# A change to a kernel

A Trainium2 kernel in Tile for eight cores. Each change is traced through the code before it is run; then its result is given, and at the end why.

## The inputs

From the reference program:

~~~python
kernel_name = 'mk_flamingo_gated_d1_seqx_r2_88a314'
~~~

The reference program's inputs, by name, type and shape, before any split over the cores:

~~~text
x: bfloat16 [4, 2048, 512]
ctx_1024: bfloat16 [4, 128, 512]
g_xattn: bfloat16 [1]
g_ffn: bfloat16 [1]
L0_xattn_Wq: bfloat16 [512, 512]
L0_xattn_bq: bfloat16 [512]
L0_xattn_Wk: bfloat16 [512, 512]
L0_xattn_bk: bfloat16 [512]
L0_xattn_Wv: bfloat16 [512, 512]
L0_xattn_bv: bfloat16 [512]
L0_ffn_Wr: bfloat16 [512, 8]
L0_ffn_br: bfloat16 [8]
L0_ffn_W1: bfloat16 [8, 512, 2048]
L0_ffn_b1: bfloat16 [8, 2048]
L0_ffn_W2: bfloat16 [8, 2048, 512]
L0_ffn_b2: bfloat16 [8, 512]
~~~

## The kernel

This version passes the check below.

~~~python
import contextlib
import concourse.bass as bass
from concourse import mybir
from concourse.libnrt import (
    PhysicalAddress,
    get_dma_mask_from_physical,
    logical_to_physical_core_id,
)
from concourse.masks import make_identity
BF = mybir.dt.bfloat16
F32 = mybir.dt.float32
U32 = mybir.dt.uint32
AF = mybir.ActivationFunctionType
ALU = mybir.AluOpType
AX = mybir.AxisListType
ET = mybir.EngineType
P = 128
D = 512
KT = D // P
F = 2048
FT = F // P
T = 8
CTX = 128
E = 8
EPS = 1e-5
def input_shard_spec():
    return {
        "x": (("core_a", "core_b"), "hbm", None),
        "ctx_1024": (("core_a", "core_b"), None, None),
    }
def rank0_of(arm):
    rank = arm.logical % 8
    dst = logical_to_physical_core_id(arm.logical - rank, arm.node_id_4 & 1, trn_type="TRN2")
    pa = PhysicalAddress.from_phys(dst, node_id=arm.node_id_4)
    mask = get_dma_mask_from_physical(arm.pa.phys, dst)
    return rank, pa, mask
def kernel(tc, ins, outs):
    nc = tc.nc
    x_in = ins["x"][0, :, :].rearrange("(t p) d -> t p d", p=P)
    out_v = outs[0][:, :, :].rearrange("b (h t p) d -> t p (b h) d", h=2, p=P)
    W1 = ins["L0_ffn_W1"]
    W2 = ins["L0_ffn_W2"]
    groups = [list(range(8))]
    with (
        tc.sbuf_pool(name="w", bufs=1) as wp,
        tc.sbuf_pool(name="st", bufs=4) as sp,
        tc.psum_pool(name="ps", bufs=1) as pp,
        contextlib.ExitStack() as es,
    ):
        att = contextlib.ExitStack()
        ap = att.enter_context(tc.sbuf_pool(name="att", bufs=1))
        ctx_sb = wp.tile([P, D], BF, name="ctx_sb")
        wk = ap.tile([P, KT, D], BF, name="wk")
        wq = ap.tile([P, KT, D], BF, name="wq")
        wv = ap.tile([P, KT, D], BF, name="wv")
        xs = [wp.tile([P, 4, D], BF, name=f"x{t}") for t in range(2)]
        w1 = [wp.tile([P, KT, 512], BF, name=f"w1_{c}") for c in range(4)]
        w2 = [wp.tile([P, 4, D], BF, name=f"w2_{c}") for c in range(4)]
        land = [wp.tile([P, 8, D], BF, name=f"land{t}") for t in range(T)]
        peer = wp.tile([1, E], F32, name="peer")
        cc = es.enter_context(
            tc.collective(replica_groups=groups, sems=T + 1, shared_outs=[peer[:]] + [l[:] for l in land])
        )
        nc.sync.dma_start(ctx_sb[:], ins["ctx_1024"][0])
        nc.sync.dma_start(wk[:], ins["L0_xattn_Wk"].rearrange("(k p) h -> p k h", p=P))
        for j in range(2):
            nc.scalar.dma_start(xs[j][:], x_in[4 * j : 4 * j + 4].rearrange("t p d -> p t d"))
        nc.sync.dma_start(wq[:], ins["L0_xattn_Wq"].rearrange("(k p) h -> p k h", p=P))
        nc.sync.dma_start(wv[:], ins["L0_xattn_Wv"].rearrange("(k p) h -> p k h", p=P))
        bq_sb = wp.tile([P, KT], BF, name="bq_sb")
        nc.gpsimd.dma_start(bq_sb[:], ins["L0_xattn_bq"].rearrange("(k p) -> p k", p=P), allow_slow_non_contiguous=True)
        g_bc = wp.tile([P, 2], BF, name="g_bc")
        nc.gpsimd.dma_start(g_bc[:, 0:1], ins["g_xattn"].rearrange("(o d) -> o d", o=1).broadcast_to([P, 1]))
        nc.gpsimd.dma_start(g_bc[:, 1:2], ins["g_ffn"].rearrange("(o d) -> o d", o=1).broadcast_to([P, 1]))
        bv_bc = wp.tile([P, D], BF, name="bv_bc")
        nc.gpsimd.dma_start(bv_bc[:], ins["L0_xattn_bv"].rearrange("(o d) -> o d", o=1).broadcast_to([P, D]))
        b1_raw = wp.tile([P, P], BF, name="b1_raw")
        nc.sync.dma_start(b1_raw[:], ins["L0_ffn_b1"].rearrange("e (t f) -> (e t) f", f=P))
        wr_bf = wp.tile([P, KT, E], BF, name="wr_bf")
        nc.sync.dma_start(wr_bf[:], ins["L0_ffn_Wr"].rearrange("(k p) e -> p k e", p=P))
        br_bf = wp.tile([1, E], BF, name="br_bf")
        nc.sync.dma_start(br_bf[:], ins["L0_ffn_br"].rearrange("(o e) -> o e", o=1))
        ident = wp.tile([P, P], BF, name="ident")
        make_identity(nc, ident[:])
        ones = wp.tile([P, 1], BF, name="ones")
        nc.vector.memset(ones[:], 1.0)
        mhalf = wp.tile([P, 8], F32, name="mhalf")
        nc.vector.memset(mhalf[:], -0.5)
        sel = wp.tile([P, P], BF, name="sel")
        nc.vector.memset(sel[:], 0.0)
        nc.vector.memset(sel[0:1, :], 1.0)
        nc.vector.memset(sel[32:33, :], 1.0)
        tg = wp.tile([P, 2], F32, name="tg")
        nc.scalar.activation(tg[:], g_bc[:], AF.Tanh)
        tgx = wp.tile([P, 1], F32, name="tgx")
        nc.vector.tensor_scalar(tgx[:], tg[:, 0:1], float(1.0 / D**0.5), None, ALU.mult)
        wr = wp.tile([P, KT, E], F32, name="wr")
        nc.vector.tensor_copy(wr[:], wr_bf[:])
        def evict(i, out, in_):
            if i % 2:
                nc.vector.tensor_copy(out, in_)
            else:
                nc.scalar.copy(out, in_)
        warm = ap.tile([P, 512], BF, name="warm")
        nc.vector.memset(warm[:], 0.0)
        wps = pp.tile([P, 512], F32, name="wps", tag="mm", bufs=4)
        for i in range(10):
            nc.tensor.matmul(wps[:], warm[:, 0:P], warm[:], start=True, stop=True)
        ctxT = wp.tile([P, KT, CTX], BF, name="ctxT")
        tp = pp.tile([P, KT, P], BF, name="tp", tag="tp", bufs=2)
        for k in range(KT):
            nc.tensor.transpose(tp[:, k], ctx_sb[:, k * P : (k + 1) * P], ident[:])
        evict(0, ctxT[:], tp[:])
        bqe = ap.tile([P, KT, P], BF, name="bqe")
        nc.gpsimd.memset(bqe[:], 0.0)
        nc.gpsimd.tensor_copy(bqe[:, :, 0:1], bq_sb[:].unsqueeze(2))
        nc.gpsimd.tensor_copy(bqe[:, :, 32:33], bq_sb[:].unsqueeze(2))
        k0t = ap.tile([P, KT, CTX], BF, name="k0t")
        kps = pp.tile([P, KT, CTX], F32, name="kps", tag="mm", bufs=4)
        for h in range(KT):
            for k in range(KT):
                nc.tensor.matmul(kps[:, h], wk[:, k, h * P : (h + 1) * P], ctxT[:, k], start=(k == 0), stop=(k == KT - 1))
        evict(1, k0t[:], kps[:])
        wqT = ap.tile([P, KT, D], BF, name="wqT")
        for h in range(KT):
            tp = pp.tile([P, KT, P], BF, name="tp", tag="tp", bufs=2)
            for k in range(KT):
                nc.tensor.transpose(tp[:, k], wq[:, k, h * P : (h + 1) * P], ident[:])
            evict(h, wqT[:, h], tp[:].rearrange("p k c -> p (k c)"))
        a_sb = wp.tile([P, KT, CTX], BF, name="a_sb")
        aps = pp.tile([P, KT, CTX], F32, name="aps", tag="mm", bufs=4)
        for k in range(KT):
            for h in range(KT):
                nc.tensor.matmul(aps[:, k], wqT[:, h, k * P : (k + 1) * P], k0t[:, h], start=(h == 0), stop=(h == KT - 1))
        evict(0, a_sb[:], aps[:])
        sbp = pp.tile([P, CTX], F32, name="sbp", tag="s", bufs=1)
        for h in range(KT):
            nc.tensor.matmul(sbp[:], bqe[:, h], k0t[:, h], start=(h == 0), stop=(h == KT - 1))
        sb = wp.tile([P, CTX], BF, name="sb")
        nc.vector.tensor_copy(sb[:], sbp[:])
        nc.vector.tensor_tensor(sb[32:64, :], sbp[32:64, :], sb[32:64, :], ALU.subtract)
        v_sb = wp.tile([P, D], BF, name="v_sb")
        vps = pp.tile([P, D], F32, name="vps", tag="mm", bufs=4)
        for k in range(KT):
            nc.tensor.matmul(vps[:], ctxT[:, k], wv[:, k], start=(k == 0), stop=(k == KT - 1))
        vtmp = ap.tile([P, D], F32, name="vtmp")
        nc.vector.tensor_tensor(vtmp[:], vps[:], bv_bc[:], ALU.add)
        nc.vector.tensor_scalar(v_sb[:], vtmp[:], tgx[:], None, ALU.mult)
        b1T = wp.tile([P, E, FT], F32, name="b1T")
        tp = pp.tile([P, KT, P], BF, name="tp", tag="tp", bufs=2)
        nc.tensor.transpose(tp[:, 0], b1_raw[:], ident[:])
        nc.vector.tensor_copy(b1T[:].rearrange("p e t -> p (e t)"), tp[:, 0])
        def rstd(mv, n):
            ve = sp.tile([P, n], F32, name="ve")
            nc.vector.tensor_scalar(ve[:], mv[:, :, 1], EPS, None, ALU.add)
            rs = sp.tile([P, n], F32, name="rs")
            nc.gpsimd.tensor_tensor(rs[:], ve[:], mhalf[:, 0:n], ALU.pow)
            return rs
        n1T = [ap.tile([P, KT, P], BF, name=f"n1T{t}") for t in range(T)]
        for g in range(4):
            mv = sp.tile([P, 2, 2], F32, name="mv")
            for i in range(2):
                t = 2 * g + i
                st = sp.tile([P, 6], F32, name="st")
                nc.vector.bn_stats(st[:], xs[t // 4][:, t % 4])
                nc.vector.bn_aggr(mv[:, i], st[:])
            rs = rstd(mv, 2)
            for i in range(2):
                t = 2 * g + i
                n1 = ap.tile([P, D], BF, name="n1", bufs=4)
                nc.vector.tensor_scalar(
                    n1[:], xs[t // 4][:, t % 4], mv[:, i, 0:1], rs[:, i : i + 1], ALU.subtract, ALU.mult
                )
                tp = pp.tile([P, KT, P], BF, name="tp", tag="tp", bufs=2)
                for k in range(KT):
                    nc.tensor.transpose(tp[:, k], n1[:, k * P : (k + 1) * P], ident[:])
                nc.scalar.copy(n1T[t][:], tp[:])
        gps = pp.tile([P, 16], F32, name="gps", tag="g", bufs=1)
        n2T = [wp.tile([P, KT, 512], BF, name=f"n2T{c}") for c in range(2)]
        x1 = [wp.tile([P, D], F32, name=f"x1_{t}") for t in range(T)]
        n2 = [wp.tile([P, D], BF, name=f"n2_{t}") for t in range(T)]
        pT = []
        for g in range(2):
            s = pp.tile([P, 4, CTX], F32, name="s", tag="s", bufs=1)
            for i in range(4):
                t = 4 * g + i
                for k in range(KT):
                    nc.tensor.matmul(s[:, i], n1T[t][:, k], a_sb[:, k], start=(k == 0), stop=False)
                nc.tensor.matmul(s[:, i], sel[:], sb[:], start=False, stop=True)
            nm = sp.tile([P, 4], F32, name="nm")
            nc.vector.tensor_reduce(nm[:], s[:], AX.X, ALU.max, negate=True)
            pr = ap.tile([P, 4, CTX], F32, name="pr", bufs=2)
            sm = sp.tile([P, 4], F32, name="sm")
            for i in range(4):
                nc.scalar.activation(pr[:, i], s[:, i], AF.Exp, bias=nm[:, i : i + 1], accum_out=sm[:, i : i + 1])
            rsm = sp.tile([P, 4], F32, name="rsm")
            nc.vector.reciprocal(rsm[:], sm[:])
            pn = ap.tile([P, 4, CTX], BF, name="pn", bufs=2)
            nc.vector.tensor_tensor(pn[:], pr[:], rsm[:].unsqueeze(2).broadcast_to([P, 4, CTX]), ALU.mult)
            tp = pp.tile([P, KT, P], BF, name="tp", tag="tp", bufs=2)
            for i in range(4):
                nc.tensor.transpose(tp[:, i], pn[:, i], ident[:])
            pTg = ap.tile([P, 4, P], BF, name="pT", bufs=2)
            nc.vector.tensor_copy(pTg[:], tp[:])
            pT.append(pTg)
        for g in range(4):
            mv = sp.tile([P, 2, 2], F32, name="mv")
            for i in range(2):
                t = 2 * g + i
                o = pp.tile([P, D], F32, name="o", tag="mm", bufs=4)
                nc.tensor.matmul(o[:], ident[:], xs[t // 4][:, t % 4], start=True, stop=False)
                nc.tensor.matmul(o[:], pT[t // 4][:, t % 4], v_sb[:], start=False, stop=True)
                nc.scalar.copy(x1[t][:], o[:])
                st = sp.tile([P, 6], F32, name="st")
                nc.vector.bn_stats(st[:], o[:])
                nc.vector.bn_aggr(mv[:, i], st[:])
            rs = rstd(mv, 2)
            for i in range(2):
                t = 2 * g + i
                nc.vector.tensor_scalar(
                    n2[t][:], x1[t][:], mv[:, i, 0:1], rs[:, i : i + 1], ALU.subtract, ALU.mult
                )
                for k in range(KT):
                    nc.tensor.matmul(
                        gps[:, k : k + 1],
                        n2[t][:, k * P : (k + 1) * P],
                        ones[:],
                        start=(t == 0 and k == 0),
                        stop=(t == T - 1 and k == KT - 1),
                        skip_group_check=True,
                    )
        gsum = wp.tile([P, KT], F32, name="gsum")
        nc.vector.tensor_copy(gsum[:], gps[:, 0:KT])
        lps = pp.tile([P, 16], F32, name="lps", tag="g", bufs=1)
        for k in range(KT):
            nc.tensor.matmul(lps[0:1, 0:E], gsum[:, k : k + 1], wr[:, k], start=(k == 0), stop=(k == KT - 1))
        mine = wp.tile([1, E], F32, name="mine")
        nc.vector.tensor_copy(mine[:], lps[0:1, 0:E])
        got = cc.sems[T]
        for arm in tc.SwitchCoreId([ET.Pool], n=128):
            to = PhysicalAddress(arm.pa.node_id, arm.pa.rid, arm.pa.pnc ^ 1)
            cc.remote_dma(
                peer[:], mine[:], remote_sem=got, pid=to.pnc, routing_id=to.rid, dma_engine_mask=1
            )
        cc.wait_inc(got, 1, acquire=[peer[:]])
        for t in range(T):
            tp = pp.tile([P, KT, P], BF, name="tp", tag="tp", bufs=2)
            for k in range(KT):
                nc.tensor.transpose(tp[:, k], n2[t][:, k * P : (k + 1) * P], ident[:])
            evict(t, n2T[t // 4][:, :, (t % 4) * P : (t % 4 + 1) * P], tp[:])
        att.close()
        fp = es.enter_context(tc.sbuf_pool(name="ffn", bufs=1, reuse_waits="tile"))
        lg = wp.tile([1, E], F32, name="lg")
        nc.vector.tensor_tensor(lg[:], mine[:], peer[:], ALU.add)
        nc.vector.scalar_tensor_tensor(lg[:], lg[:], 1.0 / 2048, br_bf[:], ALU.mult, ALU.add)
        mx = wp.tile([1, 8], F32, name="mx")
        ix = wp.tile([1, 8], U32, name="ix")
        nc.vector.max(mx[:], lg[:])
        nc.vector.max_index(ix[:], mx[:], lg[:])
        e_sp = nc.sync.value_load(ix[0:1, 0:1], min_val=0, max_val=E - 1)
        e_pool = nc.gpsimd.value_load(ix[0:1, 0:1], min_val=0, max_val=E - 1)
        for c in range(4):
            nc.sync.dma_start(
                w1[c][:],
                W1[bass.ds(e_sp, 1), :, c * 512 : (c + 1) * 512].rearrange("o (k p) f -> p (o k) f", p=P),
            )
        for c in range(4):
            nc.sync.dma_start(
                w2[c][:],
                W2[bass.ds(e_sp, 1), c * 512 : (c + 1) * 512, :].rearrange("o (k p) f -> p (o k) f", p=P),
            )
        b2_bc = fp.tile([P, D], BF, name="b2_bc")
        nc.sync.dma_start(b2_bc[:], ins["L0_ffn_b2"][bass.ds(e_sp, 1), :].broadcast_to([P, D]))
        b1 = wp.tile([P, FT], F32, name="b1")
        nc.gpsimd.tensor_copy(b1[:], b1T[:, bass.ds(e_pool, 1), :].rearrange("p o t -> p (o t)"))
        tb2 = fp.tile([P, D], F32, name="tb2")
        nc.gpsimd.tensor_scalar(tb2[:], b2_bc[:], tg[:, 1:2], None, ALU.mult)
        for t in range(T):
            nc.gpsimd.tensor_tensor(x1[t][:], x1[t][:], tb2[:], ALU.add)
        if True:
            for c in range(2):
                hT = [fp.tile([P, 512], BF, name=f"hT{f}") for f in range(FT)]
                for f in range(FT):
                    ps = pp.tile([P, 512], F32, name="h", tag="mm", bufs=4)
                    for k in range(KT):
                        nc.tensor.matmul(
                            ps[:],
                            w1[f // 4][:, k, (f % 4) * P : (f % 4 + 1) * P],
                            n2T[c][:, k],
                            start=(k == 0),
                            stop=(k == KT - 1),
                        )
                    if f % 2:
                        nc.vector.tensor_scalar(hT[f][:], ps[:], b1[:, f : f + 1], 0.0, ALU.add, ALU.max)
                    else:
                        nc.scalar.activation(hT[f][:], ps[:], AF.Relu, bias=b1[:, f : f + 1])
                for tt in range(4):
                    t = c * 4 + tt
                    ps = pp.tile([P, 512], F32, name="y", tag="mm", bufs=4)
                    for f in range(FT):
                        nc.tensor.matmul(
                            ps[:],
                            hT[f][:, tt * P : (tt + 1) * P],
                            w2[f // 4][:, f % 4],
                            start=(f == 0),
                            stop=(f == FT - 1),
                        )
                    ot = fp.tile([P, D], BF, name=f"ot{t}")
                    nc.vector.scalar_tensor_tensor(ot[:], ps[:], tg[:, 1:2], x1[t][:], ALU.mult, ALU.add)
                    recv = cc.sems[t]
                    for arm in tc.SwitchCoreId([ET.Pool, ET.SP], n=256):
                        rank, pa, mask = rank0_of(arm)
                        if rank:
                            cc.remote_dma(
                                land[t][:, rank], ot[:], remote_sem=recv, pid=pa.pnc, routing_id=pa.rid, dma_engine_mask=mask
                            )
                        else:
                            nc.sync.dma_start(out_v[t, :, 0], ot[:])
                            cc.wait_inc(recv, 80, acquire=[land[t][:]])
                            nc.sync.dma_start(out_v[t, :, 1:8], land[t][:, 1:8])
~~~

## The check

Each version is built for the chip and then run in the instruction-level simulator with its race detector on. The run must end, and the outputs must be finite and agree with the reference within bounds. A version can fail by a data race, a semaphore race, a deadlock, NaN or inf, wrong values, a read of memory that it has not written, or a refusal by the build. The simulator fills memory that was never written with NaN and refuses most reads of bytes that still belong to an earlier tile. Tile gives a tile its slot at its first write; tiles of one tag take their slots in the order in which the code first writes them, while other ready work may be reordered; a deadlock over slots is found when the kernel is built. The race detector takes semaphore waits and drains, with what follows from them, as order. Queue order serves between TensorE's matmuls and transposes, except in the row-tile case below; on another engine it does not order a compute instruction's write after an earlier compute instruction's read, whatever the distance. It also counts as data races, when nothing orders them, two engines on one PSUM bank and 32-partition quadrant, reads included; two matmuls from different row tiles of one tiling mode into one bank and quadrant; and two Pool instructions in which different Q7 cores both read or both write the same 16 partitions, the cores being counted from each operand's start partition. A wait on an engine's compute instruction covers its earlier compute instructions. Most reads of SBUF or PSUM bytes last written under another tensor's name are refused, padding included.

## Change 1, to the kernel above

~~~diff
--- before.py
+++ after.py
@@ -6,7 +6,6 @@
     get_dma_mask_from_physical,
     logical_to_physical_core_id,
 )
-from concourse.masks import make_identity
 BF = mybir.dt.bfloat16
 F32 = mybir.dt.float32
 U32 = mybir.dt.uint32
@@ -23,6 +22,7 @@
 CTX = 128
 E = 8
 EPS = 1e-5
+PRE = 256
 def input_shard_spec():
     return {
         "x": (("core_a", "core_b"), "hbm", None),
@@ -49,177 +49,201 @@
     ):
         att = contextlib.ExitStack()
         ap = att.enter_context(tc.sbuf_pool(name="att", bufs=1))
-        ctx_sb = wp.tile([P, D], BF, name="ctx_sb")
+        ctx_sb = ap.tile([P, D], BF, name="ctx_sb")
         wk = ap.tile([P, KT, D], BF, name="wk")
         wq = ap.tile([P, KT, D], BF, name="wq")
         wv = ap.tile([P, KT, D], BF, name="wv")
-        xs = [wp.tile([P, 4, D], BF, name=f"x{t}") for t in range(2)]
+        xs = [ap.tile([P, 2, D], BF, name=f"x{t}") for t in range(4)]
         w1 = [wp.tile([P, KT, 512], BF, name=f"w1_{c}") for c in range(4)]
         w2 = [wp.tile([P, 4, D], BF, name=f"w2_{c}") for c in range(4)]
-        land = [wp.tile([P, 8, D], BF, name=f"land{t}") for t in range(T)]
+        w1p = wp.tile([P, E, KT, PRE], BF, name="w1p")
+        land = [wp.tile([P, 7, D], BF, name=f"land{t}") for t in range(T)]
         peer = wp.tile([1, E], F32, name="peer")
+        ident = wp.tile([P, P], BF, name="ident")
+        bqe = ap.tile([P, KT, P], BF, name="bqe")
+        warm = ap.tile([P, 512], BF, name="warm")
+        ones = wp.tile([P, 1], BF, name="ones")
+        sel = wp.tile([P, P], BF, name="sel")
+        mhalf = wp.tile([P, 1], F32, name="mhalf")
+        dummy = wp.tile([P, 1], F32, name="dummy")
+        bq_sb = wp.tile([P, KT], BF, name="bq_sb")
+        g_bc = wp.tile([P, 2], BF, name="g_bc")
+        bv_bc = ap.tile([P, D], BF, name="bv_bc")
+        b1_raw = ap.tile([P, P], BF, name="b1_raw")
+        wr_bf = ap.tile([P, KT, E], BF, name="wr_bf")
+        br_bf = wp.tile([1, E], BF, name="br_bf")
+        tg = wp.tile([P, 2], F32, name="tg")
+        tgx = wp.tile([P, 1], F32, name="tgx")
+        wr = wp.tile([P, KT, E], F32, name="wr")
+        brh = wp.tile([1, E], F32, name="brh")
+        bvt = ap.tile([P, D], F32, name="bvt")
+        ctxT = ap.tile([P, KT, CTX], BF, name="ctxT")
+        k0t = ap.tile([P, KT, CTX], BF, name="k0t")
+        wqT = [ap.tile([P, KT, P], BF, name=f"wqT{k}") for k in range(KT)]
+        a_sb = ap.tile([P, KT, CTX], BF, name="a_sb")
+        sb = ap.tile([P, CTX], BF, name="sb")
+        v_sb = ap.tile([P, D], BF, name="v_sb")
+        b1T = wp.tile([P, E, FT], F32, name="b1T")
+        n1T = [ap.tile([P, KT, P], BF, name=f"n1T{t}") for t in range(T)]
+        n2T = [wp.tile([P, KT, 512], BF, name=f"n2T{c}") for c in range(2)]
+        x1 = [wp.tile([P, D], F32, name=f"x1_{t}") for t in range(T)]
+        n2 = [ap.tile([P, D], BF, name=f"n2_{t}") for t in range(T)]
+        gsum = wp.tile([P, KT], F32, name="gsum")
+        mine = wp.tile([1, E], F32, name="mine")
+        man = contextlib.ExitStack()
+        man.enter_context(tc.manual_schedule())
+        nc.gpsimd.memset(ident[:], 0.0)
+        nc.gpsimd.affine_select(
+            out=ident[:], in_=ident[:], compare_op=ALU.not_equal, fill=1.0, base=0, pattern=[[-1, P]], channel_multiplier=1
+        )
         cc = es.enter_context(
             tc.collective(replica_groups=groups, sems=T + 1, shared_outs=[peer[:]] + [l[:] for l in land])
         )
+        nc.gpsimd.memset(bqe[:], 0.0)
+        def xsl(t):
+            return xs[t // 2][:, t % 2]
+        for j in range(4):
+            nc.scalar.dma_start(xs[j][:], x_in[2 * j : 2 * j + 2].rearrange("t p d -> p t d"))
         nc.sync.dma_start(ctx_sb[:], ins["ctx_1024"][0])
         nc.sync.dma_start(wk[:], ins["L0_xattn_Wk"].rearrange("(k p) h -> p k h", p=P))
-        for j in range(2):
-            nc.scalar.dma_start(xs[j][:], x_in[4 * j : 4 * j + 4].rearrange("t p d -> p t d"))
+        nc.sync.dma_start(bq_sb[:], ins["L0_xattn_bq"].rearrange("(k p) -> p k", p=P), allow_slow_non_contiguous=True)
         nc.sync.dma_start(wq[:], ins["L0_xattn_Wq"].rearrange("(k p) h -> p k h", p=P))
+        nc.sync.dma_start(g_bc[:, 0:1], ins["g_xattn"].rearrange("(o d) -> o d", o=1).broadcast_to([P, 1]))
+        nc.sync.dma_start(g_bc[:, 1:2], ins["g_ffn"].rearrange("(o d) -> o d", o=1).broadcast_to([P, 1]))
         nc.sync.dma_start(wv[:], ins["L0_xattn_Wv"].rearrange("(k p) h -> p k h", p=P))
-        bq_sb = wp.tile([P, KT], BF, name="bq_sb")
-        nc.gpsimd.dma_start(bq_sb[:], ins["L0_xattn_bq"].rearrange("(k p) -> p k", p=P), allow_slow_non_contiguous=True)
-        g_bc = wp.tile([P, 2], BF, name="g_bc")
-        nc.gpsimd.dma_start(g_bc[:, 0:1], ins["g_xattn"].rearrange("(o d) -> o d", o=1).broadcast_to([P, 1]))
-        nc.gpsimd.dma_start(g_bc[:, 1:2], ins["g_ffn"].rearrange("(o d) -> o d", o=1).broadcast_to([P, 1]))
-        bv_bc = wp.tile([P, D], BF, name="bv_bc")
-        nc.gpsimd.dma_start(bv_bc[:], ins["L0_xattn_bv"].rearrange("(o d) -> o d", o=1).broadcast_to([P, D]))
-        b1_raw = wp.tile([P, P], BF, name="b1_raw")
+        nc.sync.dma_start(bv_bc[:], ins["L0_xattn_bv"].rearrange("(o d) -> o d", o=1).broadcast_to([P, D]))
         nc.sync.dma_start(b1_raw[:], ins["L0_ffn_b1"].rearrange("e (t f) -> (e t) f", f=P))
-        wr_bf = wp.tile([P, KT, E], BF, name="wr_bf")
         nc.sync.dma_start(wr_bf[:], ins["L0_ffn_Wr"].rearrange("(k p) e -> p k e", p=P))
-        br_bf = wp.tile([1, E], BF, name="br_bf")
         nc.sync.dma_start(br_bf[:], ins["L0_ffn_br"].rearrange("(o e) -> o e", o=1))
-        ident = wp.tile([P, P], BF, name="ident")
-        make_identity(nc, ident[:])
-        ones = wp.tile([P, 1], BF, name="ones")
+        for e in range(E):
+            nc.sync.dma_start(w1p[:, e], W1[e, :, 0:PRE].rearrange("(k p) f -> p k f", p=P))
+        nc.vector.memset(warm[:], 0.0)
         nc.vector.memset(ones[:], 1.0)
-        mhalf = wp.tile([P, 8], F32, name="mhalf")
-        nc.vector.memset(mhalf[:], -0.5)
-        sel = wp.tile([P, P], BF, name="sel")
         nc.vector.memset(sel[:], 0.0)
         nc.vector.memset(sel[0:1, :], 1.0)
         nc.vector.memset(sel[32:33, :], 1.0)
-        tg = wp.tile([P, 2], F32, name="tg")
-        nc.scalar.activation(tg[:], g_bc[:], AF.Tanh)
-        tgx = wp.tile([P, 1], F32, name="tgx")
-        nc.vector.tensor_scalar(tgx[:], tg[:, 0:1], float(1.0 / D**0.5), None, ALU.mult)
-        wr = wp.tile([P, KT, E], F32, name="wr")
-        nc.vector.tensor_copy(wr[:], wr_bf[:])
-        def evict(i, out, in_):
-            if i % 2:
-                nc.vector.tensor_copy(out, in_)
-            else:
-                nc.scalar.copy(out, in_)
-        warm = ap.tile([P, 512], BF, name="warm")
-        nc.vector.memset(warm[:], 0.0)
+        nc.gpsimd.memset(mhalf[:], -0.5)
+        nc.scalar.activation(dummy[:], ones[:], AF.Exp)
         wps = pp.tile([P, 512], F32, name="wps", tag="mm", bufs=4)
-        for i in range(10):
-            nc.tensor.matmul(wps[:], warm[:, 0:P], warm[:], start=True, stop=True)
-        ctxT = wp.tile([P, KT, CTX], BF, name="ctxT")
-        tp = pp.tile([P, KT, P], BF, name="tp", tag="tp", bufs=2)
-        for k in range(KT):
-            nc.tensor.transpose(tp[:, k], ctx_sb[:, k * P : (k + 1) * P], ident[:])
-        evict(0, ctxT[:], tp[:])
-        bqe = ap.tile([P, KT, P], BF, name="bqe")
-        nc.gpsimd.memset(bqe[:], 0.0)
+        def fill(n):
+            for i in range(n):
+                nc.tensor.matmul(wps[:], warm[:, 0:P], warm[:], start=True, stop=True)
+        def tpose(src):
+            tp = pp.tile([P, KT, P], BF, name="tp", tag="tp", bufs=2)
+            for k in range(len(src)):
+                nc.tensor.transpose(tp[:, k], src[k], ident[:])
+            return tp
+        def cols(ap_):
+            return [ap_[:, k * P : (k + 1) * P] for k in range(KT)]
+        def stats(src):
+            st = sp.tile([P, 6], F32, name="st")
+            nc.vector.bn_stats(st[:], src)
+            mv = sp.tile([P, 2], F32, name="mv")
+            nc.vector.bn_aggr(mv[:], st[:])
+            rs = sp.tile([P, 1], F32, name="rs")
+            nc.gpsimd.scalar_tensor_tensor(rs[:], mv[:, 1:2], EPS, mhalf[:], ALU.add, ALU.pow)
+            return mv, rs
+        def norm1(t, mv, rs, eng):
+            n1 = ap.tile([P, D], BF, name="n1", bufs=4)
+            eng.tensor_scalar(n1[:], xsl(t), mv[:, 0:1], rs[:], ALU.subtract, ALU.mult)
+            return n1
+        def n1_T(t, n1):
+            tp = tpose(cols(n1))
+            nc.scalar.copy(n1T[t][:], tp[:])
+        fill(7)
+        tp = tpose(cols(ctx_sb))
+        nc.vector.tensor_copy(ctxT[:], tp[:])
+        fill(3)
+        s0 = stats(xsl(0))
+        s1 = stats(xsl(1))
         nc.gpsimd.tensor_copy(bqe[:, :, 0:1], bq_sb[:].unsqueeze(2))
         nc.gpsimd.tensor_copy(bqe[:, :, 32:33], bq_sb[:].unsqueeze(2))
-        k0t = ap.tile([P, KT, CTX], BF, name="k0t")
         kps = pp.tile([P, KT, CTX], F32, name="kps", tag="mm", bufs=4)
         for h in range(KT):
             for k in range(KT):
                 nc.tensor.matmul(kps[:, h], wk[:, k, h * P : (h + 1) * P], ctxT[:, k], start=(k == 0), stop=(k == KT - 1))
-        evict(1, k0t[:], kps[:])
-        wqT = ap.tile([P, KT, D], BF, name="wqT")
+        n1_0 = norm1(0, *s0, nc.vector)
+        n1_1 = norm1(1, *s1, nc.gpsimd)
+        nc.scalar.copy(k0t[:], kps[:])
+        n1_T(0, n1_0)
+        n1_T(1, n1_1)
+        s2 = stats(xsl(2))
+        s3 = stats(xsl(3))
+        n1_2 = norm1(2, *s2, nc.vector)
+        n1_3 = norm1(3, *s3, nc.gpsimd)
+        for k in range(KT):
+            tp = tpose(cols(wq[:, k]))
+            if k % 2:
+                nc.scalar.copy(wqT[k][:], tp[:])
+            else:
+                nc.vector.tensor_copy(wqT[k][:], tp[:])
+        sbp = pp.tile([P, CTX], F32, name="sbp", tag="s", bufs=2)
         for h in range(KT):
-            tp = pp.tile([P, KT, P], BF, name="tp", tag="tp", bufs=2)
-            for k in range(KT):
-                nc.tensor.transpose(tp[:, k], wq[:, k, h * P : (h + 1) * P], ident[:])
-            evict(h, wqT[:, h], tp[:].rearrange("p k c -> p (k c)"))
-        a_sb = wp.tile([P, KT, CTX], BF, name="a_sb")
+            nc.tensor.matmul(sbp[:], bqe[:, h], k0t[:, h], start=(h == 0), stop=(h == KT - 1))
         aps = pp.tile([P, KT, CTX], F32, name="aps", tag="mm", bufs=4)
         for k in range(KT):
             for h in range(KT):
-                nc.tensor.matmul(aps[:, k], wqT[:, h, k * P : (k + 1) * P], k0t[:, h], start=(h == 0), stop=(h == KT - 1))
-        evict(0, a_sb[:], aps[:])
-        sbp = pp.tile([P, CTX], F32, name="sbp", tag="s", bufs=1)
-        for h in range(KT):
-            nc.tensor.matmul(sbp[:], bqe[:, h], k0t[:, h], start=(h == 0), stop=(h == KT - 1))
-        sb = wp.tile([P, CTX], BF, name="sb")
+                nc.tensor.matmul(aps[:, k], wqT[k][:, h], k0t[:, h], start=(h == 0), stop=(h == KT - 1))
         nc.vector.tensor_copy(sb[:], sbp[:])
         nc.vector.tensor_tensor(sb[32:64, :], sbp[32:64, :], sb[32:64, :], ALU.subtract)
-        v_sb = wp.tile([P, D], BF, name="v_sb")
-        vps = pp.tile([P, D], F32, name="vps", tag="mm", bufs=4)
-        for k in range(KT):
-            nc.tensor.matmul(vps[:], ctxT[:, k], wv[:, k], start=(k == 0), stop=(k == KT - 1))
-        vtmp = ap.tile([P, D], F32, name="vtmp")
-        nc.vector.tensor_tensor(vtmp[:], vps[:], bv_bc[:], ALU.add)
-        nc.vector.tensor_scalar(v_sb[:], vtmp[:], tgx[:], None, ALU.mult)
-        b1T = wp.tile([P, E, FT], F32, name="b1T")
-        tp = pp.tile([P, KT, P], BF, name="tp", tag="tp", bufs=2)
-        nc.tensor.transpose(tp[:, 0], b1_raw[:], ident[:])
-        nc.vector.tensor_copy(b1T[:].rearrange("p e t -> p (e t)"), tp[:, 0])
-        def rstd(mv, n):
-            ve = sp.tile([P, n], F32, name="ve")
-            nc.vector.tensor_scalar(ve[:], mv[:, :, 1], EPS, None, ALU.add)
-            rs = sp.tile([P, n], F32, name="rs")
-            nc.gpsimd.tensor_tensor(rs[:], ve[:], mhalf[:, 0:n], ALU.pow)
-            return rs
-        n1T = [ap.tile([P, KT, P], BF, name=f"n1T{t}") for t in range(T)]
-        for g in range(4):
-            mv = sp.tile([P, 2, 2], F32, name="mv")
-            for i in range(2):
-                t = 2 * g + i
-                st = sp.tile([P, 6], F32, name="st")
-                nc.vector.bn_stats(st[:], xs[t // 4][:, t % 4])
-                nc.vector.bn_aggr(mv[:, i], st[:])
-            rs = rstd(mv, 2)
-            for i in range(2):
-                t = 2 * g + i
-                n1 = ap.tile([P, D], BF, name="n1", bufs=4)
-                nc.vector.tensor_scalar(
-                    n1[:], xs[t // 4][:, t % 4], mv[:, i, 0:1], rs[:, i : i + 1], ALU.subtract, ALU.mult
-                )
-                tp = pp.tile([P, KT, P], BF, name="tp", tag="tp", bufs=2)
+        nc.scalar.copy(a_sb[:], aps[:])
+        n1_T(2, n1_2)
+        n1_T(3, n1_3)
+        nc.scalar.activation(tg[:], g_bc[:], AF.Tanh)
+        nc.gpsimd.tensor_scalar(tgx[:], tg[:, 0:1], float(1.0 / D**0.5), None, ALU.mult)
+        nc.gpsimd.tensor_scalar(bvt[:], bv_bc[:], tgx[:], None, ALU.mult)
+        s4 = stats(xsl(4))
+        s5 = stats(xsl(5))
+        n1_4 = norm1(4, *s4, nc.vector)
+        n1_5 = norm1(5, *s5, nc.gpsimd)
+        scr = {}
+        def front(g):
+            s = pp.tile([P, 2, CTX], F32, name="s", tag="s", bufs=2)
+            for i in range(2):
                 for k in range(KT):
-                    nc.tensor.transpose(tp[:, k], n1[:, k * P : (k + 1) * P], ident[:])
-                nc.scalar.copy(n1T[t][:], tp[:])
-        gps = pp.tile([P, 16], F32, name="gps", tag="g", bufs=1)
-        n2T = [wp.tile([P, KT, 512], BF, name=f"n2T{c}") for c in range(2)]
-        x1 = [wp.tile([P, D], F32, name=f"x1_{t}") for t in range(T)]
-        n2 = [wp.tile([P, D], BF, name=f"n2_{t}") for t in range(T)]
-        pT = []
-        for g in range(2):
-            s = pp.tile([P, 4, CTX], F32, name="s", tag="s", bufs=1)
-            for i in range(4):
-                t = 4 * g + i
-                for k in range(KT):
-                    nc.tensor.matmul(s[:, i], n1T[t][:, k], a_sb[:, k], start=(k == 0), stop=False)
+                    nc.tensor.matmul(s[:, i], n1T[2 * g + i][:, k], a_sb[:, k], start=(k == 0), stop=False)
                 nc.tensor.matmul(s[:, i], sel[:], sb[:], start=False, stop=True)
-            nm = sp.tile([P, 4], F32, name="nm")
+            nm = sp.tile([P, 2], F32, name="nm")
             nc.vector.tensor_reduce(nm[:], s[:], AX.X, ALU.max, negate=True)
-            pr = ap.tile([P, 4, CTX], F32, name="pr", bufs=2)
-            sm = sp.tile([P, 4], F32, name="sm")
-            for i in range(4):
+            pr = ap.tile([P, 2, CTX], BF, name="pr", bufs=2)
+            sm = sp.tile([P, 2], F32, name="sm")
+            for i in range(2):
                 nc.scalar.activation(pr[:, i], s[:, i], AF.Exp, bias=nm[:, i : i + 1], accum_out=sm[:, i : i + 1])
-            rsm = sp.tile([P, 4], F32, name="rsm")
+            scr[g] = (pr, sm)
+        def soft(g):
+            pr, sm = scr[g]
+            rsm = sp.tile([P, 2], F32, name="rsm")
             nc.vector.reciprocal(rsm[:], sm[:])
-            pn = ap.tile([P, 4, CTX], BF, name="pn", bufs=2)
-            nc.vector.tensor_tensor(pn[:], pr[:], rsm[:].unsqueeze(2).broadcast_to([P, 4, CTX]), ALU.mult)
-            tp = pp.tile([P, KT, P], BF, name="tp", tag="tp", bufs=2)
-            for i in range(4):
-                nc.tensor.transpose(tp[:, i], pn[:, i], ident[:])
-            pTg = ap.tile([P, 4, P], BF, name="pT", bufs=2)
-            nc.vector.tensor_copy(pTg[:], tp[:])
-            pT.append(pTg)
-        for g in range(4):
-            mv = sp.tile([P, 2, 2], F32, name="mv")
+            pn = ap.tile([P, 2, CTX], BF, name="pn", bufs=2)
+            for i in range(2):
+                nc.vector.tensor_scalar(pn[:, i], pr[:, i], rsm[:, i : i + 1], None, ALU.mult)
+            tp = tpose([pn[:, 0], pn[:, 1]])
+            pT = ap.tile([P, 2, P], BF, name="pT", bufs=2)
+            nc.scalar.copy(pT[:], tp[:, 0:2])
+            return pT
+        back = {}
+        def attend(g, pT):
             for i in range(2):
                 t = 2 * g + i
                 o = pp.tile([P, D], F32, name="o", tag="mm", bufs=4)
-                nc.tensor.matmul(o[:], ident[:], xs[t // 4][:, t % 4], start=True, stop=False)
-                nc.tensor.matmul(o[:], pT[t // 4][:, t % 4], v_sb[:], start=False, stop=True)
+                nc.tensor.matmul(o[:], ident[:], xsl(t), start=True, stop=False)
+                nc.tensor.matmul(o[:], pT[:, i], v_sb[:], start=False, stop=True)
+                mvr = stats(o[:])
                 nc.scalar.copy(x1[t][:], o[:])
-                st = sp.tile([P, 6], F32, name="st")
-                nc.vector.bn_stats(st[:], o[:])
-                nc.vector.bn_aggr(mv[:, i], st[:])
-            rs = rstd(mv, 2)
+                back[t] = (o, *mvr)
+        gps = pp.tile([P, 16], F32, name="gps", tag="g", bufs=1)
+        def norm2(g):
             for i in range(2):
                 t = 2 * g + i
-                nc.vector.tensor_scalar(
-                    n2[t][:], x1[t][:], mv[:, i, 0:1], rs[:, i : i + 1], ALU.subtract, ALU.mult
-                )
+                o, mv, rs = back[t]
+                if i:
+                    nb = sp.tile([P, 1], F32, name="nb")
+                    nc.gpsimd.tensor_scalar(nb[:], mv[:, 0:1], rs[:], -1.0, ALU.mult, ALU.mult)
+                    nc.scalar.activation(n2[t][:], o[:], AF.Identity, bias=nb[:], scale=rs[:])
+                else:
+                    nc.vector.tensor_scalar(n2[t][:], x1[t][:], mv[:, 0:1], rs[:], ALU.subtract, ALU.mult)
+        def gaccum(g):
+            for t in (2 * g, 2 * g + 1):
                 for k in range(KT):
                     nc.tensor.matmul(
                         gps[:, k : k + 1],
@@ -229,13 +253,57 @@
                         stop=(t == T - 1 and k == KT - 1),
                         skip_group_check=True,
                     )
-        gsum = wp.tile([P, KT], F32, name="gsum")
+        front(0)
+        n1_T(4, n1_4)
+        n1_T(5, n1_5)
+        vps = pp.tile([P, D], F32, name="vps", tag="mm", bufs=4)
+        for k in range(KT):
+            nc.tensor.matmul(vps[:], ctxT[:, k], wv[:, k], start=(k == 0), stop=(k == KT - 1))
+        front(1)
+        nc.vector.scalar_tensor_tensor(v_sb[:], vps[:], tgx[:], bvt[:], ALU.mult, ALU.add)
+        pT = soft(0)
+        s6 = stats(xsl(6))
+        s7 = stats(xsl(7))
+        n1_6 = norm1(6, *s6, nc.vector)
+        n1_7 = norm1(7, *s7, nc.gpsimd)
+        front(2)
+        attend(0, pT)
+        pT = soft(1)
+        n1_T(6, n1_6)
+        n1_T(7, n1_7)
+        nc.gpsimd.tensor_copy(wr[:], wr_bf[:])
+        nc.gpsimd.tensor_scalar(brh[:], br_bf[:], 0.5, None, ALU.mult)
+        norm2(0)
+        attend(1, pT)
+        front(3)
+        gaccum(0)
+        pT = soft(2)
+        norm2(1)
+        attend(2, pT)
+        gaccum(1)
+        tp = tpose([b1_raw[:]])
+        nc.vector.tensor_copy(b1T[:].rearrange("p e t -> p (e t)"), tp[:, 0])
+        pT = soft(3)
+        norm2(2)
+        attend(3, pT)
+        gaccum(2)
+        norm2(3)
+        def n2_T(t, eng):
+            tp = tpose(cols(n2[t]))
+            dst = n2T[t // 4][:, :, (t % 4) * P : (t % 4 + 1) * P]
+            if eng:
+                nc.scalar.copy(dst, tp[:])
+            else:
+                nc.vector.tensor_copy(dst, tp[:])
+        n2_T(0, 1)
+        n2_T(1, 1)
+        gaccum(3)
         nc.vector.tensor_copy(gsum[:], gps[:, 0:KT])
+        n2_T(2, 1)
         lps = pp.tile([P, 16], F32, name="lps", tag="g", bufs=1)
         for k in range(KT):
             nc.tensor.matmul(lps[0:1, 0:E], gsum[:, k : k + 1], wr[:, k], start=(k == 0), stop=(k == KT - 1))
-        mine = wp.tile([1, E], F32, name="mine")
-        nc.vector.tensor_copy(mine[:], lps[0:1, 0:E])
+        nc.vector.scalar_tensor_tensor(mine[:], lps[0:1, 0:E], 1.0 / 2048, brh[:], ALU.mult, ALU.add)
         got = cc.sems[T]
         for arm in tc.SwitchCoreId([ET.Pool], n=128):
             to = PhysicalAddress(arm.pa.node_id, arm.pa.rid, arm.pa.pnc ^ 1)
@@ -243,26 +311,30 @@
                 peer[:], mine[:], remote_sem=got, pid=to.pnc, routing_id=to.rid, dma_engine_mask=1
             )
         cc.wait_inc(got, 1, acquire=[peer[:]])
-        for t in range(T):
-            tp = pp.tile([P, KT, P], BF, name="tp", tag="tp", bufs=2)
-            for k in range(KT):
-                nc.tensor.transpose(tp[:, k], n2[t][:, k * P : (k + 1) * P], ident[:])
-            evict(t, n2T[t // 4][:, :, (t % 4) * P : (t % 4 + 1) * P], tp[:])
-        att.close()
-        fp = es.enter_context(tc.sbuf_pool(name="ffn", bufs=1, reuse_waits="tile"))
+        n2_T(3, 0)
+        n2_T(4, 1)
         lg = wp.tile([1, E], F32, name="lg")
         nc.vector.tensor_tensor(lg[:], mine[:], peer[:], ALU.add)
-        nc.vector.scalar_tensor_tensor(lg[:], lg[:], 1.0 / 2048, br_bf[:], ALU.mult, ALU.add)
         mx = wp.tile([1, 8], F32, name="mx")
         ix = wp.tile([1, 8], U32, name="ix")
         nc.vector.max(mx[:], lg[:])
         nc.vector.max_index(ix[:], mx[:], lg[:])
+        n2_T(5, 1)
+        n2_T(6, 0)
+        n2_T(7, 1)
         e_sp = nc.sync.value_load(ix[0:1, 0:1], min_val=0, max_val=E - 1)
         e_pool = nc.gpsimd.value_load(ix[0:1, 0:1], min_val=0, max_val=E - 1)
+        e_pe = nc.tensor.value_load(ix[0:1, 0:1], min_val=0, max_val=E - 1)
+        b1 = wp.tile([P, FT], F32, name="b1")
+        nc.gpsimd.tensor_copy(b1[:], b1T[:, bass.ds(e_pool, 1), :].rearrange("p o t -> p (o t)"))
+        man.close()
+        att.close()
+        fp = es.enter_context(tc.sbuf_pool(name="ffn", bufs=1, reuse_waits="tile"))
         for c in range(4):
+            lo = PRE if c == 0 else 0
             nc.sync.dma_start(
-                w1[c][:],
-                W1[bass.ds(e_sp, 1), :, c * 512 : (c + 1) * 512].rearrange("o (k p) f -> p (o k) f", p=P),
+                w1[c][:, :, lo:],
+                W1[bass.ds(e_sp, 1), :, c * 512 + lo : (c + 1) * 512].rearrange("o (k p) f -> p (o k) f", p=P),
             )
         for c in range(4):
             nc.sync.dma_start(
@@ -271,36 +343,40 @@
             )
         b2_bc = fp.tile([P, D], BF, name="b2_bc")
         nc.sync.dma_start(b2_bc[:], ins["L0_ffn_b2"][bass.ds(e_sp, 1), :].broadcast_to([P, D]))
-        b1 = wp.tile([P, FT], F32, name="b1")
-        nc.gpsimd.tensor_copy(b1[:], b1T[:, bass.ds(e_pool, 1), :].rearrange("p o t -> p (o t)"))
         tb2 = fp.tile([P, D], F32, name="tb2")
         nc.gpsimd.tensor_scalar(tb2[:], b2_bc[:], tg[:, 1:2], None, ALU.mult)
         for t in range(T):
             nc.gpsimd.tensor_tensor(x1[t][:], x1[t][:], tb2[:], ALU.add)
+        hT = {}
+        def mm1(c, f):
+            ps = pp.tile([P, 512], F32, name="h", tag="mm", bufs=4)
+            for k in range(KT):
+                if f * P < PRE:
+                    wt = w1p[:, bass.ds(e_pe, 1), k, f * P : (f + 1) * P].rearrange("p o f -> p (o f)")
+                else:
+                    wt = w1[f // 4][:, k, (f % 4) * P : (f % 4 + 1) * P]
+                nc.tensor.matmul(ps[:], wt, n2T[c][:, k], start=(k == 0), stop=(k == KT - 1))
+            h = fp.tile([P, 512], BF, name=f"hT{f}", bufs=2 if f * P < PRE else 1)
+            hT[c, f] = h
+            if f % 2:
+                nc.vector.tensor_scalar(h[:], ps[:], b1[:, f : f + 1], 0.0, ALU.add, ALU.max)
+            else:
+                nc.scalar.activation(h[:], ps[:], AF.Relu, bias=b1[:, f : f + 1])
+        npre = PRE // P
+        for c in range(2):
+            for f in range(npre):
+                mm1(c, f)
         if True:
             for c in range(2):
-                hT = [fp.tile([P, 512], BF, name=f"hT{f}") for f in range(FT)]
-                for f in range(FT):
-                    ps = pp.tile([P, 512], F32, name="h", tag="mm", bufs=4)
-                    for k in range(KT):
-                        nc.tensor.matmul(
-                            ps[:],
-                            w1[f // 4][:, k, (f % 4) * P : (f % 4 + 1) * P],
-                            n2T[c][:, k],
-                            start=(k == 0),
-                            stop=(k == KT - 1),
-                        )
-                    if f % 2:
-                        nc.vector.tensor_scalar(hT[f][:], ps[:], b1[:, f : f + 1], 0.0, ALU.add, ALU.max)
-                    else:
-                        nc.scalar.activation(hT[f][:], ps[:], AF.Relu, bias=b1[:, f : f + 1])
+                for f in range(npre, FT):
+                    mm1(c, f)
                 for tt in range(4):
                     t = c * 4 + tt
                     ps = pp.tile([P, 512], F32, name="y", tag="mm", bufs=4)
                     for f in range(FT):
                         nc.tensor.matmul(
                             ps[:],
-                            hT[f][:, tt * P : (tt + 1) * P],
+                            hT[c, f][:, tt * P : (tt + 1) * P],
                             w2[f // 4][:, f % 4],
                             start=(f == 0),
                             stop=(f == FT - 1),
@@ -312,9 +388,9 @@
                         rank, pa, mask = rank0_of(arm)
                         if rank:
                             cc.remote_dma(
-                                land[t][:, rank], ot[:], remote_sem=recv, pid=pa.pnc, routing_id=pa.rid, dma_engine_mask=mask
+                                land[t][:, rank - 1], ot[:], remote_sem=recv, pid=pa.pnc, routing_id=pa.rid, dma_engine_mask=mask
                             )
                         else:
                             nc.sync.dma_start(out_v[t, :, 0], ot[:])
                             cc.wait_inc(recv, 80, acquire=[land[t][:]])
-                            nc.sync.dma_start(out_v[t, :, 1:8], land[t][:, 1:8])
+                            nc.sync.dma_start(out_v[t, :, 1:8], land[t][:])
~~~

### Trace

1. The hunks in order.
- The `make_identity` import goes and `PRE = 256` arrives.
- Several tiles move from `wp` to `ap`: `ctx_sb`, `xs` (now four tiles of `[P, 2, D]`), `bv_bc`, `b1_raw`, `wr_bf`, `ctxT`, `a_sb`, `sb`, `v_sb`, `n2`.
- `w1p` `[P, 8, 4, 256]` is new, and `land` shrinks to 7 rows.
- A `manual_schedule` opens. The identity is built with `affine_select`. Input loads move to sync.
- The attention part becomes helper functions. PSUM tags are `mm` bufs=4, `tp` bufs=2, `s` now bufs=2, `g` bufs=1.
- `wqT` now has four tiles, and `pr` becomes bf16.
- `mine` holds the scaled logits plus half the bias. The `n2_T` calls interleave with the exchange.
- `e_pe` is loaded on TensorE. `w1[0]` is loaded only from column 256. `mm1` runs f = 0, 1 for both c first.
- Remote writes go to `land[t][:, rank - 1]`.

2. Output indices. Does `rank - 1` match the store? Ranks 1..7 write rows 0..6 of seven, and `out_v[t, :, 1:8]` takes `land[t][:]`, which is seven rows. Row 0 goes to output row 1, and row 6 to row 7. The receive side still waits for 80 on `cc.sems[t]` and acquires the whole tile, all rows of which are now written. This closes.

3. Partly written `w1[0]`. Columns 256..511 are loaded (`lo = PRE`). Readers with f = 2 take (2 % 4) * 128 = 256 to 384, and f = 3 takes 384 to 512. f = 0 and 1 read `w1p`, since 0 and 128 are below 256; `w1p[:, e]` is filled for e = 0..7 with columns 0:256. For f = 4, `w1[1]` is loaded whole. No unwritten byte is read.

4. Router arithmetic. Each core forms `lps / 2048 + 0.5 * br`, and the pair's sum gives the mean plus `br`, as the old two-step form did. `brh` is written on Pool before `mine` reads it. `lps` follows the `gsum` copy, which releases the single `g` slot. Values agree.

5. Changed attention maths. Old `wqT[:, h]` held all k for block h; new `wqT[k][:, h]` holds the transpose of `wq[:, k]` block h, which is the same block. `v_sb = vps * tgx + bv * tgx` equals the old product. The odd-tile norm is `rs * o - mean * rs`, the same as subtract then multiply. `gps` keeps one start at t = 0, k = 0 and accumulates in disjoint columns, the Trainium skill's idiom of `first_mm` only on the first matmul in that bank and quadrant. Values hold.

6. SBUF space. The large `wp` tiles are `w1` 16 KiB, `w2` 16, `w1p` 8*4*256*2 = 16384 bytes, `land` 8*7*1024 = 57344 bytes, `x1` 16 KiB, `n2T` 8 KiB: 128 KiB, with a few KiB of small ones. `ap` holds wk, wq, wv 12, xs 8, n1T 8, n2 8, n1 4, wqT 4 and about 14 of smaller ones, near 58 KiB; the `ffn` pool comes after `att.close()` and is smaller. Around 190 KiB stands against roughly 208 usable, so the margin exceeds 5 KiB.

7. Slot order under the manual schedule. Does a tile wait on a release issued later on the same engine?
- `mm`: wps, kps, aps, vps fill four slots; the o tiles of `attend(0)` and `attend(1)` take them in turn. `attend(2)` reuses the slots of `attend(0)`, whose last readers are in `attend(0)` itself and in `norm2(0)`, written before `attend(1)`. `attend(3)` needs `norm2(1)`, written before `attend(2)`.
- `s`: sbp, front(0), front(1), front(2), front(3) alternate two slots. front(1) needs the two vector reads of `sbp`, written earlier; front(2) needs the exps of front(0), also earlier.
- `tp`: each tile's copy is written right after its transposes.
No cycle appears.

8. PSUM space. Do the tags still fit? Pool `pp` serves the whole kernel, and all its tags belong to it.
- Before: `mm` 4 (wps, kps, aps, vps, o, h, y), `tp` 2, `s` 1 (`sbp` and `s` both with `bufs=1`), `g` 1 (gps and lps). That is 8 slots.
- After: `mm` 4 (`wps` still says `bufs=4`), `tp` 2, `s` 2 (`name="sbp", tag="s", bufs=2` and `name="s", tag="s", bufs=2`), `g` 1. That is 9 slots.
The raw bytes are smaller than a bank for some: `tp` 4*128*2 = 1024, `s` 2*128*4 = 1024, `gps` 64. Unpadded they would make 8192 + 2048 + 2048 + 64 = 12352 bytes, which fits 16384. But a PSUM tile is padded to one bank, and two live tiles never share a bank. So each slot costs 2048 bytes: 9 * 2048 = 18432 against 16384 per partition, the 8 banks of 2 KiB that the Trainium skill's PSUM page gives. The passing code filled exactly 8, so the ninth has no place. Nothing in the diff drops a slot elsewhere: the later `h` and `y` tiles keep `mm` `bufs=4`, and `lps` keeps `g`.

9. Operand legality elsewhere. Pool reads only SBUF: `mv`, `mhalf`, `xsl(t)`, `bv_bc`, `wr_bf`. VectorE takes one PSUM tensor at a time: `vps` with `bvt`, `lps` with `brh`, and `sbp[32:64]` with `sb[32:64]`. The transposes write bf16 into bf16 tiles in pairs. `pT` copies only `tp[:, 0:2]`, and the bias transpose reads only `tp[:, 0]`, so unwritten columns of `tp` stay unread. All Pool operands in the `bqe` pair start at partition 0, so cores keep their own partitions.

10. Weighing. Indices, values, slot order and SBUF hold. The one fault is the ninth PSUM bank from raising `s` to two buffers; it depends on no schedule and is met when the pool is laid out, before any instruction runs. The remaining doubt is whether sub-bank tiles could be packed together, which the padding to one bank excludes. The forecast is that the build refuses for lack of PSUM space.

Verdict before the run: the build refuses it (chance of passing: 10 in 100).

### Result

The version was refused by the build.

~~~text
ValueError: I-250: Engine Pool is invalid for TensorScalarPtr instruction. Must be DVE. A scalar_tensor_tensor runs only on the Vector engine (DVE), and the compiler refuses the program. Use nc.vector.scalar_tensor_tensor
~~~

## Trying a fix

The message says that `scalar_tensor_tensor` runs only on DVE, yet is issued on Pool. The only such call is in `stats`: `nc.gpsimd.scalar_tensor_tensor(rs[:], mv[:, 1:2], EPS, mhalf[:], ALU.add, ALU.pow)`; the other two are on `nc.vector`. Change 1 fused the passing `rstd` pair into it. Step 9 checked memories, not the engine. A repair can supply (var + EPS) ** -0.5 in forms that already passed: a vector add into `ve`, then a Pool `tensor_tensor` with `ALU.pow`. The message does not show step 8's bank count, which likely stands behind it: 4 + 2 + 2 + 1 = 9 of 8. `gps` is first written after `front(3)`, so `gps` and `lps` can take turns in tag `s`, which keeps the two score buffers.

~~~diff
--- before.py
+++ after.py
@@ -142,5 +142,7 @@
             nc.vector.bn_aggr(mv[:], st[:])
             rs = sp.tile([P, 1], F32, name="rs")
-            nc.gpsimd.scalar_tensor_tensor(rs[:], mv[:, 1:2], EPS, mhalf[:], ALU.add, ALU.pow)
+            ve = sp.tile([P, 1], F32, name="ve")
+            nc.vector.tensor_scalar(ve[:], mv[:, 1:2], EPS, None, ALU.add)
+            nc.gpsimd.tensor_tensor(rs[:], ve[:], mhalf[:], ALU.pow)
             return mv, rs
         def norm1(t, mv, rs, eng):
@@ -232,5 +234,5 @@
                 nc.scalar.copy(x1[t][:], o[:])
                 back[t] = (o, *mvr)
-        gps = pp.tile([P, 16], F32, name="gps", tag="g", bufs=1)
+        gps = pp.tile([P, 16], F32, name="gps", tag="s", bufs=2)
         def norm2(g):
             for i in range(2):
@@ -301,5 +303,5 @@
         nc.vector.tensor_copy(gsum[:], gps[:, 0:KT])
         n2_T(2, 1)
-        lps = pp.tile([P, 16], F32, name="lps", tag="g", bufs=1)
+        lps = pp.tile([P, 16], F32, name="lps", tag="s", bufs=2)
         for k in range(KT):
             nc.tensor.matmul(lps[0:1, 0:E], gsum[:, k : k + 1], wr[:, k], start=(k == 0), stop=(k == KT - 1))
~~~

The refused form is gone, and both replacements use engines and operations of the passing kernel. PSUM comes to 4 + 2 + 2 = 8 banks. In tag `s` the first writes run sbp, four score tiles, gps, lps; gps follows the exps of front(2), and lps those of front(3), all written earlier, so no slot cycle arises. `ve` adds a few bytes. The remaining risk is another refusal behind the first, such as the Pool `tensor_scalar` forms or the `e_pe` slice. Chance of passing: 72 in 100.

The patched version passed the check.

The run confirms that the patched version builds and passes; it was not run on a chip. The patch cures the reported fault and keeps two score buffers. It gives up the fused Pool instruction. "The other two are on `nc.vector`" is false: there are three, writing `v_sb`, `mine` and `ot`. The `gps` and `lps` hunks were not run alone, so their need is unproven.

## Why change 1 failed

The trace forecast a PSUM refusal, but the message names an instruction form. `scalar_tensor_tensor` runs only on the Vector engine, and the build refuses it on Pool wherever its operands lie. The rule comes from the message.

Before the change, the passing `rstd` kept within it: a Vector `tensor_scalar` added `EPS` into `ve`, and a Pool `tensor_tensor` applied `ALU.pow`. Each form was legal on its engine. The change moved both steps into one Pool call in `stats`, met first at `s0 = stats(xsl(0))`. Splitting it again leaves the arithmetic (var + `EPS`) ** -0.5 as it was.

The bank excess that step 8 counts is a separate matter, which no message reported. The patched version removes it as well, since `gps` and `lps` share tag `s`, so its pass does not show whether nine padded slots alone would be refused.

On a chip. The build refuses this version, so no program exists and nothing reaches a chip.

The trace in hindsight. The forecast of a refusal was met, by a wrong cause: step 8's ninth PSUM bank, where the message names an instruction on Pool. Step 8's count follows from the padding rule (9 * 2048 = 18432 against 16384), but no run tested it alone.

Step 9 was where the cause lay. It says "Pool reads only SBUF", which is true, but tested memory alone and never whether Pool may run `scalar_tensor_tensor`.

Step 10 is false: "The one fault is the ninth PSUM bank"; the `stats` call is another, and the one reported. Its "met when the pool is laid out, before any instruction runs" is unsupported as to which refusal comes first. Step 1's "Input loads move to sync" holds only for the loads that Pool issued; the `xs` loads stay on `nc.scalar`.

To carry over. When a change fuses two operations into one or moves them to another engine, check that the engine may run that instruction form at all, besides which memory its operands lie in.
